# Shared four-bank PSUM pool for projections and transposes, split start-up of the first body and the weights, and a halved tail for the last body

A Trainium2 kernel in raw Bass, reviewed for correctness before it was run.

## The reference

~~~python
import numpy as np
import jax
import jax.numpy as jnp
def _softmax(x, axis=-1):
    return jax.nn.softmax(x, axis=axis)
def _gelu(x):
    return jax.nn.gelu(x, approximate=True)
def _silu(x):
    return jax.nn.silu(x)
def _sigmoid(x):
    return jax.nn.sigmoid(x)
def _layernorm(x, axis=-1, eps=1e-05):
    m = jnp.mean(x, axis=axis, keepdims=True)
    v = jnp.var(x, axis=axis, keepdims=True)
    return (x - m) / jnp.sqrt(v + eps)
def _scatter_add(tgt, idx, src, axis=0):
    return tgt.at[idx].add(src)
def _segment_sum(src, seg, n):
    return jax.ops.segment_sum(src, seg, n)
kernel_name = 'mk_rec_standalone_d1_rec_r8_585824'
def setup_inputs(seed: int=0):
    np.random.seed(seed)
    _w = jnp.asarray
    def _rec_inputs():
        import jax
        import jax.numpy as jnp
        _rk = jax.random.key(seed)
        r_x = -0.000154596 + 0.999967 * jax.random.normal(jax.random.fold_in(_rk, 1), (2048, 64, 128), jnp.float32)
        return r_x
    r_x = _rec_inputs()
    def _L0_rec_setup():
        import jax, jax.numpy as jnp
        import numpy as np
        B, F, E = (2048, 64, 128)
        ATT_D, HEADS = (32, 4)
        def _split_heads(t):
            b, f, _ = t.shape
            return t.reshape(b, f, HEADS, ATT_D).transpose(2, 0, 1, 3)
        key = jax.random.key(seed)
        k0, k1, k2, k3, k4 = jax.random.split(key, 5)
        return {'x': jax.random.normal(k0, (B, F, E), dtype=jnp.float32), 'W_query': jax.random.normal(k1, (E, ATT_D * HEADS), dtype=jnp.float32) * 0.05, 'W_key': jax.random.normal(k2, (E, ATT_D * HEADS), dtype=jnp.float32) * 0.05, 'W_value': jax.random.normal(k3, (E, ATT_D * HEADS), dtype=jnp.float32) * 0.05, 'W_res': jax.random.normal(k4, (E, ATT_D * HEADS), dtype=jnp.float32) * 0.05}
    _L0_rec_all = _L0_rec_setup()
    _L0_rec_in = {k: v for k, v in _L0_rec_all.items() if k in ('W_query', 'W_key', 'W_value', 'W_res')}
    del _L0_rec_all
    return {'r_x': r_x, 'L0_rec_W_query': _L0_rec_in['W_query'], 'L0_rec_W_key': _L0_rec_in['W_key'], 'L0_rec_W_value': _L0_rec_in['W_value'], 'L0_rec_W_res': _L0_rec_in['W_res']}
def reference(r_x, L0_rec_W_query, L0_rec_W_key, L0_rec_W_value, L0_rec_W_res):
    import jax
    import jax.numpy as jnp
    def _L0_rec_ref(x, W_query, W_key, W_value, W_res):
        import jax, jax.numpy as jnp
        import numpy as np
        B, F, E = (2048, 64, 128)
        ATT_D, HEADS = (32, 4)
        def _split_heads(t):
            b, f, _ = t.shape
            return t.reshape(b, f, HEADS, ATT_D).transpose(2, 0, 1, 3)
        q = _split_heads(jnp.einsum('bfe,ed->bfd', x, W_query))
        k = _split_heads(jnp.einsum('bfe,ed->bfd', x, W_key))
        v = _split_heads(jnp.einsum('bfe,ed->bfd', x, W_value))
        scores = jnp.einsum('hbqd,hbkd->hbqk', q, k)
        attn = jax.nn.softmax(scores, axis=-1)
        out = jnp.einsum('hbqk,hbkd->hbqd', attn, v)
        out = out.transpose(1, 2, 0, 3).reshape(x.shape[0], x.shape[1], HEADS * ATT_D)
        out = out + jnp.einsum('bfe,ed->bfd', x, W_res)
        return jax.nn.relu(out)
    y = _L0_rec_ref(r_x, L0_rec_W_query, L0_rec_W_key, L0_rec_W_value, L0_rec_W_res)
    return y
_drawn_inputs = setup_inputs
def setup_inputs(seed=0):
    import zlib
    import numpy as np
    out = dict(_drawn_inputs(seed))
    spreads = {}
    factors = {}
    for name, (base, spread) in spreads.items():
        noise = np.random.default_rng([zlib.crc32(name.encode()), seed]).standard_normal(out[name].shape)
        drawn = base * np.exp(spread * noise) if base else spread * noise
        out[name] = jnp.asarray(drawn.astype(out[name].dtype))
    for name, factor in factors.items():
        out[name] = (out[name] * factor).astype(out[name].dtype)
    return out
~~~

## The kernel before

This version passed the check below.

~~~python
from contextlib import ExitStack
import concourse.bass as bass
from concourse import mybir
F32 = mybir.dt.float32
F32R = mybir.dt.float32r
ALU = mybir.AluOpType
ACT = mybir.ActivationFunctionType
AX_X = mybir.AxisListType.X
P = 128
HEADS = 4
D = 32
F = 64
BLK = 32
PAIRS = 2
SEQS = 2
TILES = 8
HALF = 2
GROUPS = TILES // HALF
BANK = 512
TOK = TILES * P
GTOK = HALF * P
QTOK = BANK
VW = D + 1
RING = 4
PAIR = 2
def attention_program(nc, x, w_query, w_key, w_value, w_res, out):
    B, _, E = x.shape
    COLS = HEADS * D
    assert E == P and COLS == P and x.shape[1] == F and F * SEQS == P
    N = B // (SEQS * TILES)
    assert N * SEQS * TILES == B and N % RING == 0 and N > 2 * RING
    x_blocks = x.rearrange("(n u s) (g t) (b i) -> n b t (u s g) i", u=TILES, s=SEQS, t=BLK, i=BLK)
    out_bodies = out.rearrange("(n u s) f e -> n (s f) u e", u=TILES, s=SEQS)
    with ExitStack() as ctx:
        def sb(name, shape, dt=F32):
            return ctx.enter_context(nc.sbuf_tensor(name, shape, dt))
        def banks(name, n=1):
            return ctx.enter_context(nc.psum_tensor(name, [P, n * BANK], F32))
        def sem(name):
            return ctx.enter_context(nc.semaphore(name))
        ident = sb("ident", [P, P])
        w_raw = sb("w_raw", [P, 4, COLS])
        w_hi = sb("w_hi", [P, 4, COLS], F32R)
        w_lo = sb("w_lo", [P, 4, COLS], F32R)
        x_in = sb("x_in", [P, 2, TOK])
        x_t = sb("x_t", [P, TOK])
        x_hi = [sb(f"x_hi{n}", [P, TOK], F32R) for n in range(PAIR)]
        x_lo = [sb(f"x_lo{n}", [P, TOK], F32R) for n in range(PAIR)]
        y = sb("y", [P, 2, TILES, COLS])
        qk = sb("qk", [P, 2, TOK])
        vr = [sb(f"vr{n}", [P, 4, GROUPS, HALF, PAIRS, VW]) for n in range(RING)]
        v_diag = [sb(f"v_diag{n}", [P, SEQS, GROUPS, HALF, PAIRS, 2, VW]) for n in range(2)]
        row_max = sb("row_max", [P, HEADS * TILES])
        shifted = [sb(f"shifted{n}", [P, TILES, HEADS, F]) for n in range(2)]
        probs_t = sb("probs_t", [P, GROUPS, HALF * PAIRS, P])
        inv_sum = sb("inv_sum", [P, TILES, HEADS])
        attn = sb("attn", [P, 2, TILES, HEADS, D])
        ps_so = banks("ps_so", HEADS)
        ps_qk, ps_vr = banks("ps_qk"), banks("ps_vr")
        ps_pt = [banks(f"ps_pt{n}") for n in range(2)]
        w_loaded = sem("w_loaded")
        x_loaded = [sem(f"x_loaded{n}") for n in range(2)]
        y_stored = [sem(f"y_stored{n}") for n in range(2)]
        ident_zero, ident_ready = sem("ident_zero"), sem("ident_ready")
        ones_ready, diag_zero = sem("ones_ready"), sem("diag_zero")
        whi_ready, wlo_ready = sem("whi_ready"), sem("wlo_ready")
        xt_done, xhi_ready, xlo_ready = sem("xt_done"), sem("xhi_ready"), sem("xlo_ready")
        s_done, max_ready, shifted_ready = sem("s_done"), sem("max_ready"), sem("shifted_ready")
        v_moved = sem("v_moved")
        o_done, inv_ready, attn_ready, y_ready = sem("o_done"), sem("inv_ready"), sem("attn_ready"), sem("y_ready")
        qk_done, qk_ready = sem("qk_done"), sem("qk_ready")
        vr_done, vr_ready = sem("vr_done"), sem("vr_ready")
        pt_done, pt_ready, sum_ready = sem("pt_done"), sem("pt_ready"), sem("sum_ready")
        block = ctx.enter_context(nc.Block())
        def run(step):
            for i in range(N + 2):
                step(i, i % RING)
        def run_looped(engine, step):
            for i in range(PAIR):
                step(i, i)
            with engine.Fori(1, N // PAIR - 1) as ring:
                for n in range(PAIR):
                    step(ring * PAIR + n, n)
            for i in range(N - PAIR, N + 1):
                step(i, i % PAIR)
        def has(i):
            return not isinstance(i, int) or 0 <= i < N
        def upto(i, g):
            return i * GROUPS + g + 1
        def halves(i, a):
            return i * 2 + a + 1
        def dma_count(i, n, each):
            return (i - n % 2) * (8 * each) + 16 * each
        @block.sync
        def _(sp):
            def load(i, n):
                for b in range(E // BLK):
                    sp.dma_start(x_in[b * BLK:(b + 1) * BLK, n % 2].rearrange("t (c i) -> t c i", i=BLK),
                                 x_blocks[i, b]).then_inc(x_loaded[n % 2], 16)
            def step(i, n):
                if has(i + 4):
                    sp.wait_ge(xt_done, i + 3)
                    load(i + 4, n)
                if has(i - 2):
                    sp.wait_ge(y_ready, i - 1)
                    sp.dma_start(out_bodies[i - 2], y[:, n % 2]).then_inc(y_stored[n % 2], 16)
            for i in range(4):
                if i >= 2:
                    sp.wait_ge(xt_done, i - 1)
                load(i, i)
            run(step)
            for n in range(2):
                sp.wait_ge(y_stored[n], 8 * N)
        @block.gpsimd
        def _(pool):
            def add_residual(i, n):
                pool.wait_ge(attn_ready, i + 1)
                if has(i - 2):
                    pool.wait_ge(y_stored[n % 2], dma_count(i - 2, n, 1))
                for b in range(2):
                    tiles, groups = slice(b * TILES // 2, (b + 1) * TILES // 2), slice(b * GROUPS // 2, (b + 1) * GROUPS // 2)
                    nc.gpsimd.tensor_tensor(
                        y[:, n % 2, tiles].rearrange("k u (p j d) -> k j (u p) d", j=2, d=D),
                        attn[:, n % 2, tiles].rearrange("k u (p j) d -> k j (u p) d", j=2),
                        vr[n][:, 2:4, groups, :, :, 0:D].rearrange("k j a t p d -> k j (a t p) d"),
                        ALU.add).then_inc(sum_ready, 1)
            def move_values(i, n, b):
                groups = slice(b * GROUPS // 2, (b + 1) * GROUPS // 2)
                pool.wait_ge(vr_ready, upto(i, b * 2 + 1))
                if has(i - 2):
                    pool.wait_ge(o_done, i - 1)
                if b == 1 and has(i - 2):
                    pool.wait_ge(sum_ready, halves(i - 2, 1))
                for j in range(2):
                    for m, seq in enumerate((1 - j, j)):
                        nc.gpsimd.tensor_copy(
                            v_diag[n % 2][j * F:(j + 1) * F, seq, groups, :, :, j].rearrange("k a t p d -> k (a t p) d"),
                            vr[n][seq * F:(seq + 1) * F, j, groups].rearrange("k a t p d -> k (a t p) d"),
                        ).then_inc(v_moved, 1)
                        if m == 0 or j == 1:
                            pool.wait_ge(v_moved, i * 8 + b * 4 + j * 2 + m + 1)
            def step(i, n):
                if has(i + 1):
                    move_values(i + 1, (n + 1) % RING, 0)
                if has(i - 1):
                    add_residual(i - 1, (n + 3) % RING)
                if has(i + 1):
                    move_values(i + 1, (n + 1) % RING, 1)
            nc.gpsimd.memset(ident[:, :], 0.0).then_inc(ident_zero, 1)
            for n in range(RING):
                last = nc.gpsimd.memset(vr[n][:, :, :, :, :, :], 1.0)
            last.then_inc(ones_ready, 1)
            for n in range(2):
                last = nc.gpsimd.memset(v_diag[n][:, :, :, :, :, :, :], 0.0)
            last.then_inc(diag_zero, 1)
            pool.wait_ge(diag_zero, 1)
            pool.wait_ge(ident_zero, 1)
            nc.gpsimd.affine_select(out=ident[:, :], in_=ident[:, :], compare_op=ALU.not_equal, fill=1.0, base=0,
                                    pattern=[[-1, P]], channel_multiplier=1).then_inc(ident_ready, 1)
            for b in range(2):
                move_values(0, 0, b)
            run(step)
        @block.tensor
        def _(pe):
            def project_qk(i, n, m, g):
                pe.wait_ge(xlo_ready, i + 1)
                if m + g > 0 or has(i - 1):
                    pe.wait_ge(qk_ready, upto(i, m * 2 + g) - 1)
                tok = slice(g * QTOK, (g + 1) * QTOK)
                nc.tensor.matmul(ps_qk[:, :], w_hi[:, m, :], x_hi[n % PAIR][:, tok], start=True, stop=False)
                nc.tensor.matmul(ps_qk[:, :], w_lo[:, m, :], x_hi[n % PAIR][:, tok], start=False, stop=False)
                nc.tensor.matmul(ps_qk[:, :], w_hi[:, m, :], x_lo[n % PAIR][:, tok], start=False,
                                 stop=True).then_inc(qk_done, 1)
            def project_vr(i, n, a):
                if a > 0 or has(i - 1):
                    pe.wait_ge(vr_ready, upto(i, a) - 1)
                w_vr_hi = w_hi[:, 2:4, :].rearrange("p w c -> p (w c)")
                w_vr_lo = w_lo[:, 2:4, :].rearrange("p w c -> p (w c)")
                for t in range(HALF):
                    ps = ps_vr[:, t * 2 * COLS:(t + 1) * 2 * COLS]
                    tok = slice((a * HALF + t) * P, (a * HALF + t + 1) * P)
                    nc.tensor.matmul(ps, x_hi[n % PAIR][:, tok], w_vr_hi, start=True, stop=False)
                    nc.tensor.matmul(ps, x_hi[n % PAIR][:, tok], w_vr_lo, start=False, stop=False)
                    last = nc.tensor.matmul(ps, x_lo[n % PAIR][:, tok], w_vr_hi, start=False, stop=True)
                last.then_inc(vr_done, 1)
            def score(i):
                for u in range(TILES):
                    for s in range(SEQS):
                        for h in range(HEADS):
                            rows, at = slice(h * D, (h + 1) * D), h * BANK + u * F
                            tok = slice((u * SEQS + s) * F, (u * SEQS + s + 1) * F)
                            last = nc.tensor.matmul(ps_so[s * F:(s + 1) * F, at:at + F], qk[rows, 0, tok],
                                                    qk[rows, 1, tok], start=True, stop=True)
                last.then_inc(s_done, 1)
            def transpose_shifted(i, n, a):
                if a >= 2 or has(i - 1):
                    pe.wait_ge(pt_ready, upto(i, a) - 2)
                for t in range(HALF):
                    for p in range(PAIRS):
                        c = t * PAIRS + p
                        pair = shifted[n % 2][:, a * HALF + t, p * 2:p * 2 + 2, :].rearrange("q j f -> q (j f)")
                        last = nc.tensor.transpose(ps_pt[a % 2][:, c * P:(c + 1) * P], pair, ident[:, :])
                last.then_inc(pt_done, 1)
            def weigh_values(i, n):
                for a in range(GROUPS):
                    for t in range(HALF):
                        for p in range(PAIRS):
                            for s in range(SEQS):
                                at = a * BANK + (t * PAIRS + p) * 2 * VW
                                last = nc.tensor.matmul(
                                    ps_so[s * F:(s + 1) * F, at:at + 2 * VW],
                                    probs_t[:, a, t * PAIRS + p, s * F:(s + 1) * F],
                                    v_diag[n % 2][:, s, a, t, p].rearrange("k j d -> k (j d)"), start=True, stop=True)
                last.then_inc(o_done, 1)
            def step(i, n):
                if has(i):
                    if has(i - 2):
                        pe.wait_ge(attn_ready, i - 1)
                    if has(i - 1):
                        pe.wait_ge(shifted_ready, i)
                    pe.wait_ge(qk_ready, upto(i, 3))
                    score(i)
                else:
                    pe.wait_ge(shifted_ready, N)
                    pe.wait_ge(attn_ready, i - 1)
                if has(i - 1):
                    transpose_shifted(i - 1, n + 1, 0)
                if has(i + 1):
                    project_qk(i + 1, n + 1, 0, 0)
                if has(i - 1):
                    transpose_shifted(i - 1, n + 1, 1)
                if has(i + 1):
                    project_vr(i + 1, n + 1, 0)
                if has(i - 1):
                    transpose_shifted(i - 1, n + 1, 2)
                if has(i + 1):
                    project_qk(i + 1, n + 1, 0, 1)
                if has(i - 1):
                    transpose_shifted(i - 1, n + 1, 3)
                if has(i + 1):
                    project_vr(i + 1, n + 1, 1)
                    project_qk(i + 1, n + 1, 1, 0)
                if has(i - 1):
                    pe.wait_ge(v_moved, (i - 1) * 8 + 8)
                    if has(i):
                        pe.wait_ge(shifted_ready, i + 1)
                    pe.wait_ge(pt_ready, upto(i - 1, 3))
                    weigh_values(i - 1, n + 1)
                if has(i + 1):
                    project_vr(i + 1, n + 1, 2)
                    project_qk(i + 1, n + 1, 1, 1)
                    project_vr(i + 1, n + 1, 3)
            pe.wait_ge(ident_ready, 1)
            pe.wait_ge(wlo_ready, 1)
            for a in range(GROUPS):
                project_qk(0, 0, a // 2, a % 2)
                project_vr(0, 0, a)
            run_looped(pe, step)
        @block.scalar
        def _(act):
            def copy_qk(i, m, g):
                act.wait_ge(qk_done, upto(i, m * 2 + g))
                if has(i - 1):
                    act.wait_ge(s_done, i)
                nc.scalar.copy(qk[:, m, g * QTOK:(g + 1) * QTOK], ps_qk[:, :]).then_inc(qk_ready, 1)
            def copy_vr(i, n, a):
                act.wait_ge(vr_done, upto(i, a))
                if has(i - 4):
                    act.wait_ge(v_moved, (i - 4) * 8 + 8)
                    act.wait_ge(sum_ready, halves(i - 4, 1))
                nc.scalar.copy(
                    vr[n][:, :, a, :, :, 0:D],
                    ps_vr[:, :].rearrange("k (t j p d) -> k j t p d", t=HALF, j=4, p=PAIRS)).then_inc(vr_ready, 1)
            def clip(i, n):
                act.wait_ge(sum_ready, halves(i, 1))
                nc.scalar.activation(y[:, n % 2].rearrange("k t c -> k (t c)"), y[:, n % 2].rearrange("k t c -> k (t c)"),
                                     ACT.Relu).then_inc(y_ready, 1)
            def exp_pt(i, a):
                act.wait_ge(pt_done, upto(i, a))
                if has(i - 1):
                    act.wait_ge(o_done, i)
                nc.scalar.activation(probs_t[:, a].rearrange("p c q -> p (c q)"), ps_pt[a % 2][:, :],
                                     ACT.Exp).then_inc(pt_ready, 1)
            def step(i, n):
                if has(i - 1):
                    exp_pt(i - 1, 0)
                if has(i + 1):
                    copy_qk(i + 1, 0, 0)
                if has(i - 1):
                    exp_pt(i - 1, 1)
                if has(i + 1):
                    copy_vr(i + 1, (n + 1) % RING, 0)
                if has(i - 1):
                    exp_pt(i - 1, 2)
                if has(i + 1):
                    copy_qk(i + 1, 0, 1)
                if has(i - 1):
                    exp_pt(i - 1, 3)
                if has(i + 1):
                    copy_vr(i + 1, (n + 1) % RING, 1)
                    copy_qk(i + 1, 1, 0)
                if has(i - 2):
                    clip(i - 2, n)
                if has(i + 1):
                    copy_vr(i + 1, (n + 1) % RING, 2)
                    copy_qk(i + 1, 1, 1)
                    copy_vr(i + 1, (n + 1) % RING, 3)
            for w, weight in enumerate((w_query, w_key)):
                act.dma_start(w_raw[:, w, :], weight).then_inc(w_loaded, 16)
            for w, weight in ((2, w_value), (3, w_res)):
                for j in range(2):
                    act.dma_start(w_raw[:, w, j * F:(j + 1) * F].rearrange("e (p d) -> e p d", p=PAIRS),
                                  weight.rearrange("e (p j d) -> e j p d", p=PAIRS, j=2)[:, j]).then_inc(w_loaded, 16)
            act.wait_ge(w_loaded, 96)
            nc.scalar.copy(w_hi[:, :, :], w_raw[:, :, :]).then_inc(whi_ready, 1)
            act.wait_ge(ones_ready, 1)
            for a in range(GROUPS):
                copy_qk(0, a // 2, a % 2)
                copy_vr(0, 0, a)
            run(step)
        @block.vector
        def _(dve):
            def transpose_x(i, n):
                dve.wait_ge(x_loaded[n % 2], dma_count(i, n, 4))
                if has(i - 1):
                    dve.wait_ge(xlo_ready, i)
                nc.vector.transpose(x_t[:, :], x_in[:, n % 2]).then_inc(xt_done, 1)
                dve.wait_ge(xt_done, i + 1)
                if has(i - 2):
                    dve.wait_ge(vr_done, upto(i - 2, 3))
                nc.vector.tensor_copy(x_hi[n % PAIR][:, :], x_t[:, :]).then_inc(xhi_ready, 1)
            def rest_of_x(i, n):
                dve.wait_ge(xhi_ready, i + 1)
                nc.vector.tensor_tensor(x_lo[n % PAIR][:, :], x_t[:, :], x_hi[n % PAIR][:, :].bitcast(F32),
                                        ALU.subtract).then_inc(xlo_ready, 1)
            def shift_scores(i, n):
                scores = ps_so[:, :].rearrange("q (h u f) -> q h u f", h=HEADS, f=F)
                dve.wait_ge(s_done, i + 1)
                nc.vector.reduce_max(row_max[:, :].rearrange("q (h u) -> q h u", h=HEADS), scores,
                                     AX_X).then_inc(max_ready, 1)
                dve.wait_ge(max_ready, i + 1)
                if has(i - 2):
                    dve.wait_ge(pt_done, upto(i - 2, 3))
                nc.vector.tensor_tensor(shifted[n % 2][:, :].rearrange("q u h f -> q h u f"), scores,
                                        row_max[:, :].rearrange("q (h u) -> q h u", h=HEADS).unsqueeze(3)
                                        .to_broadcast([P, HEADS, TILES, F]),
                                        ALU.subtract).then_inc(shifted_ready, 1)
            def normalize(i, n):
                heads = ps_so[:, :].rearrange("q (a c) -> q a c", c=BANK)[:, :, 0:HALF * HEADS * VW]
                heads = heads.rearrange("q a (m d) -> q a m d", d=VW)
                inv = inv_sum[:, :, :].rearrange("q (a t) h -> q a (t h)", t=HALF)
                dve.wait_ge(o_done, i + 1)
                nc.vector.reciprocal(inv, heads[:, :, :, D]).then_inc(inv_ready, 1)
                dve.wait_ge(inv_ready, i + 1)
                if has(i - 2):
                    dve.wait_ge(sum_ready, halves(i - 2, 1))
                nc.vector.tensor_tensor(
                    attn[:, n % 2].rearrange("q (a t) h d -> q a (t h) d", t=HALF), heads[:, :, :, 0:D],
                    inv.unsqueeze(3).to_broadcast([P, GROUPS, HALF * HEADS, D]),
                    ALU.mult).then_inc(attn_ready, 1)
            def step(i, n):
                if has(i):
                    shift_scores(i, n)
                if has(i + 2):
                    transpose_x(i + 2, (n + 2) % RING)
                if has(i - 1):
                    normalize(i - 1, n + 1)
                if has(i + 2):
                    rest_of_x(i + 2, (n + 2) % RING)
            dve.wait_ge(whi_ready, 1)
            nc.vector.tensor_tensor(w_lo[:, :, :], w_raw[:, :, :], w_hi[:, :, :].bitcast(F32),
                                    ALU.subtract).then_inc(wlo_ready, 1)
            for i in range(2):
                transpose_x(i, i)
                rest_of_x(i, i)
            run(step)
_INS = ["r_x", "L0_rec_W_query", "L0_rec_W_key", "L0_rec_W_value", "L0_rec_W_res"]
def kernel(**inputs):
    import numpy as _np
    import concourse.bacc as _bacc
    from concourse import mybir as _mybir
    from concourse.bass_utils import run_bass_kernel_spmd as _run
    nc = _bacc.Bacc("TRN2", target_bir_lowering=False, num_devices=1)
    arrays, args = {}, []
    for name in _INS:
        a = _np.ascontiguousarray(inputs[name])
        arrays[f"in_{name}_dram"] = a
        args.append(nc.dram_tensor(f"in_{name}_dram", a.shape, _mybir.dt.from_np(a.dtype), kind="ExternalInput").ap())
    shape = inputs["r_x"].shape
    out = nc.dram_tensor("out_0_dram", shape, _mybir.dt.float32, kind="ExternalOutput").ap()
    attention_program(nc, *args, out)
    r = _run(nc, [arrays], core_ids=[0])
    return r.results[0]["out_0_dram"]
~~~

## The change

The change merges the separate query/key, value/residual and transpose PSUM tensors into one four-bank tensor, `ps_ev`. Each bank passes in turn from transpose to query/key projection to value/residual projection, so the PE can run several groups ahead of ScalarE. Start-up is shortened by splitting the weight load and the first body's x preparation into halves. The drain is shortened by putting the second-to-last outputs in `ps_ev` and the last transposes in `ps_so`, and by normalizing, adding, clipping and storing the last body in two halves.

~~~diff
--- before.py
+++ after.py
@@ -55,16 +55,17 @@
         probs_t = sb("probs_t", [P, GROUPS, HALF * PAIRS, P])
         inv_sum = sb("inv_sum", [P, TILES, HEADS])
         attn = sb("attn", [P, 2, TILES, HEADS, D])
         ps_so = banks("ps_so", HEADS)
-        ps_qk, ps_vr = banks("ps_qk"), banks("ps_vr")
-        ps_pt = [banks(f"ps_pt{n}") for n in range(2)]
-        w_loaded = sem("w_loaded")
+        ps_ev = banks("ps_ev", GROUPS)
+        wqk_loaded, wvr_loaded = sem("wqk_loaded"), sem("wvr_loaded")
         x_loaded = [sem(f"x_loaded{n}") for n in range(2)]
         y_stored = [sem(f"y_stored{n}") for n in range(2)]
         ident_zero, ident_ready = sem("ident_zero"), sem("ident_ready")
         ones_ready, diag_zero = sem("ones_ready"), sem("diag_zero")
         whi_ready, wlo_ready = sem("whi_ready"), sem("wlo_ready")
+        x0_t, x0_hi, x0_lo = sem("x0_t"), sem("x0_hi"), sem("x0_lo")
+        o_half, attn_half, y_half = sem("o_half"), sem("attn_half"), sem("y_half")
         xt_done, xhi_ready, xlo_ready = sem("xt_done"), sem("xhi_ready"), sem("xlo_ready")
         s_done, max_ready, shifted_ready = sem("s_done"), sem("max_ready"), sem("shifted_ready")
         v_moved = sem("v_moved")
         o_done, inv_ready, attn_ready, y_ready = sem("o_done"), sem("inv_ready"), sem("attn_ready"), sem("y_ready")
@@ -86,8 +87,16 @@
         def has(i):
             return not isinstance(i, int) or 0 <= i < N
         def upto(i, g):
             return i * GROUPS + g + 1
+        def is_body(i, body):
+            return isinstance(i, int) and i == body
+        def bank(ps, b):
+            return ps[:, b * BANK:(b + 1) * BANK]
+        def transposed_at(i, a):
+            return bank(ps_so if is_body(i, N - 1) else ps_ev, a)
+        def outputs_at(i):
+            return ps_ev if is_body(i, N - 2) else ps_so
         def halves(i, a):
             return i * 2 + a + 1
         def dma_count(i, n, each):
             return (i - n % 2) * (8 * each) + 16 * each
@@ -98,27 +107,38 @@
                     sp.dma_start(x_in[b * BLK:(b + 1) * BLK, n % 2].rearrange("t (c i) -> t c i", i=BLK),
                                  x_blocks[i, b]).then_inc(x_loaded[n % 2], 16)
             def step(i, n):
                 if has(i + 4):
-                    sp.wait_ge(xt_done, i + 3)
+                    sp.wait_ge(xt_done, i + 2)
                     load(i + 4, n)
-                if has(i - 2):
+                if is_body(i - 2, N - 1):
+                    for b in range(2):
+                        tiles = slice(b * TILES // 2, (b + 1) * TILES // 2)
+                        sp.wait_ge(y_half, b + 1)
+                        sp.dma_start(out_bodies[i - 2][:, tiles], y[:, n % 2, tiles]).then_inc(y_stored[n % 2], 16)
+                elif has(i - 2):
                     sp.wait_ge(y_ready, i - 1)
                     sp.dma_start(out_bodies[i - 2], y[:, n % 2]).then_inc(y_stored[n % 2], 16)
-            for i in range(4):
-                if i >= 2:
-                    sp.wait_ge(xt_done, i - 1)
-                load(i, i)
+            load(0, 0)
+            sp.wait_ge(wqk_loaded, 32)
+            load(1, 1)
+            sp.wait_ge(x0_t, 2)
+            load(2, 2)
+            sp.wait_ge(xt_done, 1)
+            load(3, 3)
             run(step)
-            for n in range(2):
-                sp.wait_ge(y_stored[n], 8 * N)
+            sp.wait_ge(y_stored[0], 8 * N)
+            sp.wait_ge(y_stored[1], 8 * N + 16)
         @block.gpsimd
         def _(pool):
             def add_residual(i, n):
-                pool.wait_ge(attn_ready, i + 1)
+                if not is_body(i, N - 1):
+                    pool.wait_ge(attn_ready, i + 1)
                 if has(i - 2):
                     pool.wait_ge(y_stored[n % 2], dma_count(i - 2, n, 1))
                 for b in range(2):
+                    if is_body(i, N - 1):
+                        pool.wait_ge(attn_half, b + 1)
                     tiles, groups = slice(b * TILES // 2, (b + 1) * TILES // 2), slice(b * GROUPS // 2, (b + 1) * GROUPS // 2)
                     nc.gpsimd.tensor_tensor(
                         y[:, n % 2, tiles].rearrange("k u (p j d) -> k j (u p) d", j=2, d=D),
                         attn[:, n % 2, tiles].rearrange("k u (p j) d -> k j (u p) d", j=2),
@@ -145,40 +165,49 @@
                 if has(i - 1):
                     add_residual(i - 1, (n + 3) % RING)
                 if has(i + 1):
                     move_values(i + 1, (n + 1) % RING, 1)
+            for n in range(RING):
+                last = nc.gpsimd.memset(vr[n][:, :, :, :, :, D:VW], 1.0)
+            last.then_inc(ones_ready, 1)
             nc.gpsimd.memset(ident[:, :], 0.0).then_inc(ident_zero, 1)
-            for n in range(RING):
-                last = nc.gpsimd.memset(vr[n][:, :, :, :, :, :], 1.0)
-            last.then_inc(ones_ready, 1)
+            pool.wait_ge(ident_zero, 1)
+            nc.gpsimd.affine_select(out=ident[:, :], in_=ident[:, :], compare_op=ALU.not_equal, fill=1.0, base=0,
+                                    pattern=[[-1, P]], channel_multiplier=1).then_inc(ident_ready, 1)
             for n in range(2):
                 last = nc.gpsimd.memset(v_diag[n][:, :, :, :, :, :, :], 0.0)
             last.then_inc(diag_zero, 1)
             pool.wait_ge(diag_zero, 1)
-            pool.wait_ge(ident_zero, 1)
-            nc.gpsimd.affine_select(out=ident[:, :], in_=ident[:, :], compare_op=ALU.not_equal, fill=1.0, base=0,
-                                    pattern=[[-1, P]], channel_multiplier=1).then_inc(ident_ready, 1)
+            pool.wait_ge(ones_ready, 1)
             for b in range(2):
                 move_values(0, 0, b)
             run(step)
         @block.tensor
         def _(pe):
-            def project_qk(i, n, m, g):
-                pe.wait_ge(xlo_ready, i + 1)
-                if m + g > 0 or has(i - 1):
-                    pe.wait_ge(qk_ready, upto(i, m * 2 + g) - 1)
+            def project_qk(i, n, q):
+                g, m = q // 2, q % 2
+                if is_body(i, 0):
+                    pe.wait_ge(x0_lo, g + 1)
+                else:
+                    pe.wait_ge(xlo_ready, i)
+                if is_body(i, 1):
+                    pe.wait_ge(vr_ready, q + 1)
+                elif not is_body(i, 0):
+                    pe.wait_ge(pt_ready, upto(i - 2, q))
                 tok = slice(g * QTOK, (g + 1) * QTOK)
-                nc.tensor.matmul(ps_qk[:, :], w_hi[:, m, :], x_hi[n % PAIR][:, tok], start=True, stop=False)
-                nc.tensor.matmul(ps_qk[:, :], w_lo[:, m, :], x_hi[n % PAIR][:, tok], start=False, stop=False)
-                nc.tensor.matmul(ps_qk[:, :], w_hi[:, m, :], x_lo[n % PAIR][:, tok], start=False,
+                ps = bank(ps_ev, q)
+                nc.tensor.matmul(ps, w_hi[:, m, :], x_hi[n % PAIR][:, tok], start=True, stop=False)
+                nc.tensor.matmul(ps, w_lo[:, m, :], x_hi[n % PAIR][:, tok], start=False, stop=False)
+                nc.tensor.matmul(ps, w_hi[:, m, :], x_lo[n % PAIR][:, tok], start=False,
                                  stop=True).then_inc(qk_done, 1)
             def project_vr(i, n, a):
-                if a > 0 or has(i - 1):
-                    pe.wait_ge(vr_ready, upto(i, a) - 1)
+                if is_body(i, 0):
+                    pe.wait_ge(wlo_ready, 2)
+                pe.wait_ge(qk_ready, upto(i, a))
                 w_vr_hi = w_hi[:, 2:4, :].rearrange("p w c -> p (w c)")
                 w_vr_lo = w_lo[:, 2:4, :].rearrange("p w c -> p (w c)")
                 for t in range(HALF):
-                    ps = ps_vr[:, t * 2 * COLS:(t + 1) * 2 * COLS]
+                    ps = bank(ps_ev, a)[:, t * 2 * COLS:(t + 1) * 2 * COLS]
                     tok = slice((a * HALF + t) * P, (a * HALF + t + 1) * P)
                     nc.tensor.matmul(ps, x_hi[n % PAIR][:, tok], w_vr_hi, start=True, stop=False)
                     nc.tensor.matmul(ps, x_hi[n % PAIR][:, tok], w_vr_lo, start=False, stop=False)
                     last = nc.tensor.matmul(ps, x_lo[n % PAIR][:, tok], w_vr_hi, start=False, stop=True)
@@ -192,26 +221,32 @@
                             last = nc.tensor.matmul(ps_so[s * F:(s + 1) * F, at:at + F], qk[rows, 0, tok],
                                                     qk[rows, 1, tok], start=True, stop=True)
                 last.then_inc(s_done, 1)
             def transpose_shifted(i, n, a):
-                if a >= 2 or has(i - 1):
-                    pe.wait_ge(pt_ready, upto(i, a) - 2)
+                if is_body(i, 0) and a == 0:
+                    pe.wait_ge(ident_ready, 1)
+                if has(i + 1):
+                    pe.wait_ge(vr_ready, upto(i + 1, a))
                 for t in range(HALF):
                     for p in range(PAIRS):
                         c = t * PAIRS + p
                         pair = shifted[n % 2][:, a * HALF + t, p * 2:p * 2 + 2, :].rearrange("q j f -> q (j f)")
-                        last = nc.tensor.transpose(ps_pt[a % 2][:, c * P:(c + 1) * P], pair, ident[:, :])
+                        last = nc.tensor.transpose(transposed_at(i, a)[:, c * P:(c + 1) * P], pair, ident[:, :])
                 last.then_inc(pt_done, 1)
             def weigh_values(i, n):
                 for a in range(GROUPS):
+                    if not has(i + 2):
+                        pe.wait_ge(pt_ready, upto(i, a))
                     for t in range(HALF):
                         for p in range(PAIRS):
                             for s in range(SEQS):
                                 at = a * BANK + (t * PAIRS + p) * 2 * VW
                                 last = nc.tensor.matmul(
-                                    ps_so[s * F:(s + 1) * F, at:at + 2 * VW],
+                                    outputs_at(i)[s * F:(s + 1) * F, at:at + 2 * VW],
                                     probs_t[:, a, t * PAIRS + p, s * F:(s + 1) * F],
                                     v_diag[n % 2][:, s, a, t, p].rearrange("k j d -> k (j d)"), start=True, stop=True)
+                    if is_body(i, N - 1) and a == 1:
+                        last.then_inc(o_half, 1)
                 last.then_inc(o_done, 1)
             def step(i, n):
                 if has(i):
                     if has(i - 2):
@@ -221,117 +256,119 @@
                     pe.wait_ge(qk_ready, upto(i, 3))
                     score(i)
                 else:
                     pe.wait_ge(shifted_ready, N)
-                    pe.wait_ge(attn_ready, i - 1)
-                if has(i - 1):
-                    transpose_shifted(i - 1, n + 1, 0)
-                if has(i + 1):
-                    project_qk(i + 1, n + 1, 0, 0)
-                if has(i - 1):
-                    transpose_shifted(i - 1, n + 1, 1)
-                if has(i + 1):
+                if is_body(i, 0):
+                    for a in range(1, GROUPS):
+                        project_vr(0, 0, a)
+                if has(i - 1):
+                    for a in range(GROUPS):
+                        transpose_shifted(i - 1, n + 1, a)
+                if has(i + 1):
+                    for q in range(GROUPS):
+                        project_qk(i + 1, n + 1, q)
                     project_vr(i + 1, n + 1, 0)
                 if has(i - 1):
-                    transpose_shifted(i - 1, n + 1, 2)
-                if has(i + 1):
-                    project_qk(i + 1, n + 1, 0, 1)
-                if has(i - 1):
-                    transpose_shifted(i - 1, n + 1, 3)
-                if has(i + 1):
-                    project_vr(i + 1, n + 1, 1)
-                    project_qk(i + 1, n + 1, 1, 0)
-                if has(i - 1):
                     pe.wait_ge(v_moved, (i - 1) * 8 + 8)
-                    if has(i):
+                    if has(i + 1):
                         pe.wait_ge(shifted_ready, i + 1)
-                    pe.wait_ge(pt_ready, upto(i - 1, 3))
+                        pe.wait_ge(pt_ready, upto(i - 1, 3))
                     weigh_values(i - 1, n + 1)
                 if has(i + 1):
-                    project_vr(i + 1, n + 1, 2)
-                    project_qk(i + 1, n + 1, 1, 1)
-                    project_vr(i + 1, n + 1, 3)
-            pe.wait_ge(ident_ready, 1)
+                    for a in range(1, GROUPS):
+                        project_vr(i + 1, n + 1, a)
             pe.wait_ge(wlo_ready, 1)
-            for a in range(GROUPS):
-                project_qk(0, 0, a // 2, a % 2)
-                project_vr(0, 0, a)
+            for q in range(GROUPS):
+                project_qk(0, 0, q)
+            project_vr(0, 0, 0)
             run_looped(pe, step)
         @block.scalar
         def _(act):
-            def copy_qk(i, m, g):
-                act.wait_ge(qk_done, upto(i, m * 2 + g))
+            def copy_qk(i, q):
+                g, m = q // 2, q % 2
+                act.wait_ge(qk_done, upto(i, q))
                 if has(i - 1):
                     act.wait_ge(s_done, i)
-                nc.scalar.copy(qk[:, m, g * QTOK:(g + 1) * QTOK], ps_qk[:, :]).then_inc(qk_ready, 1)
+                nc.scalar.copy(qk[:, m, g * QTOK:(g + 1) * QTOK], bank(ps_ev, q)).then_inc(qk_ready, 1)
             def copy_vr(i, n, a):
                 act.wait_ge(vr_done, upto(i, a))
                 if has(i - 4):
                     act.wait_ge(v_moved, (i - 4) * 8 + 8)
                     act.wait_ge(sum_ready, halves(i - 4, 1))
                 nc.scalar.copy(
                     vr[n][:, :, a, :, :, 0:D],
-                    ps_vr[:, :].rearrange("k (t j p d) -> k j t p d", t=HALF, j=4, p=PAIRS)).then_inc(vr_ready, 1)
+                    bank(ps_ev, a).rearrange("k (t j p d) -> k j t p d", t=HALF, j=4, p=PAIRS)).then_inc(vr_ready, 1)
             def clip(i, n):
                 act.wait_ge(sum_ready, halves(i, 1))
                 nc.scalar.activation(y[:, n % 2].rearrange("k t c -> k (t c)"), y[:, n % 2].rearrange("k t c -> k (t c)"),
                                      ACT.Relu).then_inc(y_ready, 1)
+            def clip_half(i, n, b):
+                tiles = y[:, n % 2, b * TILES // 2:(b + 1) * TILES // 2].rearrange("k t c -> k (t c)")
+                act.wait_ge(sum_ready, halves(i, b))
+                nc.scalar.activation(tiles, tiles, ACT.Relu).then_inc(y_half, 1)
             def exp_pt(i, a):
                 act.wait_ge(pt_done, upto(i, a))
                 if has(i - 1):
                     act.wait_ge(o_done, i)
-                nc.scalar.activation(probs_t[:, a].rearrange("p c q -> p (c q)"), ps_pt[a % 2][:, :],
+                nc.scalar.activation(probs_t[:, a].rearrange("p c q -> p (c q)"), transposed_at(i, a),
                                      ACT.Exp).then_inc(pt_ready, 1)
             def step(i, n):
-                if has(i - 1):
-                    exp_pt(i - 1, 0)
-                if has(i + 1):
-                    copy_qk(i + 1, 0, 0)
-                if has(i - 1):
-                    exp_pt(i - 1, 1)
-                if has(i + 1):
+                if is_body(i, 0):
+                    for a in range(1, GROUPS):
+                        copy_vr(0, 0, a)
+                if has(i - 1):
+                    for a in range(GROUPS):
+                        exp_pt(i - 1, a)
+                if has(i + 1):
+                    for q in range(GROUPS):
+                        copy_qk(i + 1, q)
                     copy_vr(i + 1, (n + 1) % RING, 0)
-                if has(i - 1):
-                    exp_pt(i - 1, 2)
-                if has(i + 1):
-                    copy_qk(i + 1, 0, 1)
-                if has(i - 1):
-                    exp_pt(i - 1, 3)
-                if has(i + 1):
-                    copy_vr(i + 1, (n + 1) % RING, 1)
-                    copy_qk(i + 1, 1, 0)
-                if has(i - 2):
+                if is_body(i - 2, N - 1):
+                    for b in range(2):
+                        clip_half(i - 2, n, b)
+                elif has(i - 2):
                     clip(i - 2, n)
                 if has(i + 1):
-                    copy_vr(i + 1, (n + 1) % RING, 2)
-                    copy_qk(i + 1, 1, 1)
-                    copy_vr(i + 1, (n + 1) % RING, 3)
+                    for a in range(1, GROUPS):
+                        copy_vr(i + 1, (n + 1) % RING, a)
             for w, weight in enumerate((w_query, w_key)):
-                act.dma_start(w_raw[:, w, :], weight).then_inc(w_loaded, 16)
+                act.dma_start(w_raw[:, w, :], weight).then_inc(wqk_loaded, 16)
             for w, weight in ((2, w_value), (3, w_res)):
                 for j in range(2):
                     act.dma_start(w_raw[:, w, j * F:(j + 1) * F].rearrange("e (p d) -> e p d", p=PAIRS),
-                                  weight.rearrange("e (p j d) -> e j p d", p=PAIRS, j=2)[:, j]).then_inc(w_loaded, 16)
-            act.wait_ge(w_loaded, 96)
-            nc.scalar.copy(w_hi[:, :, :], w_raw[:, :, :]).then_inc(whi_ready, 1)
+                                  weight.rearrange("e (p j d) -> e j p d", p=PAIRS, j=2)[:, j]).then_inc(wvr_loaded, 16)
+            act.wait_ge(wqk_loaded, 32)
+            nc.scalar.copy(w_hi[:, 0:2, :], w_raw[:, 0:2, :]).then_inc(whi_ready, 1)
+            act.wait_ge(wvr_loaded, 64)
+            nc.scalar.copy(w_hi[:, 2:4, :], w_raw[:, 2:4, :]).then_inc(whi_ready, 1)
             act.wait_ge(ones_ready, 1)
-            for a in range(GROUPS):
-                copy_qk(0, a // 2, a % 2)
-                copy_vr(0, 0, a)
+            for q in range(GROUPS):
+                copy_qk(0, q)
+            copy_vr(0, 0, 0)
             run(step)
         @block.vector
         def _(dve):
             def transpose_x(i, n):
                 dve.wait_ge(x_loaded[n % 2], dma_count(i, n, 4))
-                if has(i - 1):
-                    dve.wait_ge(xlo_ready, i)
+                if is_body(i, 1):
+                    dve.wait_ge(x0_lo, 2)
+                else:
+                    dve.wait_ge(xlo_ready, i - 1)
                 nc.vector.transpose(x_t[:, :], x_in[:, n % 2]).then_inc(xt_done, 1)
-                dve.wait_ge(xt_done, i + 1)
+                dve.wait_ge(xt_done, i)
                 if has(i - 2):
                     dve.wait_ge(vr_done, upto(i - 2, 3))
                 nc.vector.tensor_copy(x_hi[n % PAIR][:, :], x_t[:, :]).then_inc(xhi_ready, 1)
+            def first_x(a):
+                tok = slice(a * QTOK, (a + 1) * QTOK)
+                nc.vector.transpose(x_t[:, tok], x_in[:, 0, tok]).then_inc(x0_t, 1)
+                dve.wait_ge(x0_t, a + 1)
+                nc.vector.tensor_copy(x_hi[0][:, tok], x_t[:, tok]).then_inc(x0_hi, 1)
+                dve.wait_ge(x0_hi, a + 1)
+                nc.vector.tensor_tensor(x_lo[0][:, tok], x_t[:, tok], x_hi[0][:, tok].bitcast(F32),
+                                        ALU.subtract).then_inc(x0_lo, 1)
             def rest_of_x(i, n):
-                dve.wait_ge(xhi_ready, i + 1)
+                dve.wait_ge(xhi_ready, i)
                 nc.vector.tensor_tensor(x_lo[n % PAIR][:, :], x_t[:, :], x_hi[n % PAIR][:, :].bitcast(F32),
                                         ALU.subtract).then_inc(xlo_ready, 1)
             def shift_scores(i, n):
                 scores = ps_so[:, :].rearrange("q (h u f) -> q h u f", h=HEADS, f=F)
@@ -345,9 +382,9 @@
                                         row_max[:, :].rearrange("q (h u) -> q h u", h=HEADS).unsqueeze(3)
                                         .to_broadcast([P, HEADS, TILES, F]),
                                         ALU.subtract).then_inc(shifted_ready, 1)
             def normalize(i, n):
-                heads = ps_so[:, :].rearrange("q (a c) -> q a c", c=BANK)[:, :, 0:HALF * HEADS * VW]
+                heads = outputs_at(i)[:, :].rearrange("q (a c) -> q a c", c=BANK)[:, :, 0:HALF * HEADS * VW]
                 heads = heads.rearrange("q a (m d) -> q a m d", d=VW)
                 inv = inv_sum[:, :, :].rearrange("q (a t) h -> q a (t h)", t=HALF)
                 dve.wait_ge(o_done, i + 1)
                 nc.vector.reciprocal(inv, heads[:, :, :, D]).then_inc(inv_ready, 1)
@@ -357,23 +394,47 @@
                 nc.vector.tensor_tensor(
                     attn[:, n % 2].rearrange("q (a t) h d -> q a (t h) d", t=HALF), heads[:, :, :, 0:D],
                     inv.unsqueeze(3).to_broadcast([P, GROUPS, HALF * HEADS, D]),
                     ALU.mult).then_inc(attn_ready, 1)
+            def normalize_half(i, n, b):
+                groups = slice(b * GROUPS // 2, (b + 1) * GROUPS // 2)
+                heads = ps_so[:, :].rearrange("q (a c) -> q a c", c=BANK)[:, groups, 0:HALF * HEADS * VW]
+                heads = heads.rearrange("q a (m d) -> q a m d", d=VW)
+                inv = inv_sum[:, :, :].rearrange("q (a t) h -> q a (t h)", t=HALF)[:, groups]
+                if b == 0:
+                    dve.wait_ge(o_half, 1)
+                    dve.wait_ge(sum_ready, halves(i - 2, 1))
+                else:
+                    dve.wait_ge(o_done, i + 1)
+                nc.vector.reciprocal(inv, heads[:, :, :, D]).then_inc(inv_ready, 1)
+                dve.wait_ge(inv_ready, i + 1 + b)
+                nc.vector.tensor_tensor(
+                    attn[:, n % 2].rearrange("q (a t) h d -> q a (t h) d", t=HALF)[:, groups], heads[:, :, :, 0:D],
+                    inv.unsqueeze(3).to_broadcast([P, GROUPS // 2, HALF * HEADS, D]),
+                    ALU.mult).then_inc(attn_half, 1)
             def step(i, n):
                 if has(i):
                     shift_scores(i, n)
                 if has(i + 2):
                     transpose_x(i + 2, (n + 2) % RING)
-                if has(i - 1):
+                if is_body(i - 1, N - 1):
+                    for b in range(2):
+                        normalize_half(i - 1, n + 1, b)
+                elif has(i - 1):
                     normalize(i - 1, n + 1)
                 if has(i + 2):
                     rest_of_x(i + 2, (n + 2) % RING)
-            dve.wait_ge(whi_ready, 1)
-            nc.vector.tensor_tensor(w_lo[:, :, :], w_raw[:, :, :], w_hi[:, :, :].bitcast(F32),
-                                    ALU.subtract).then_inc(wlo_ready, 1)
-            for i in range(2):
-                transpose_x(i, i)
-                rest_of_x(i, i)
+            def split_weights(w, count):
+                dve.wait_ge(whi_ready, count)
+                nc.vector.tensor_tensor(w_lo[:, w, :], w_raw[:, w, :], w_hi[:, w, :].bitcast(F32),
+                                        ALU.subtract).then_inc(wlo_ready, 1)
+            split_weights(slice(0, 2), 1)
+            dve.wait_ge(x_loaded[0], 64)
+            first_x(0)
+            first_x(1)
+            split_weights(slice(2, 4), 2)
+            transpose_x(1, 1)
+            rest_of_x(1, 1)
             run(step)
 _INS = ["r_x", "L0_rec_W_query", "L0_rec_W_key", "L0_rec_W_value", "L0_rec_W_res"]
 def kernel(**inputs):
     import numpy as _np
~~~

## The check

The check is the build for the chip, then a run in the instruction-level simulator with its race detector on. The run must end, and the outputs must be finite and agree with the reference within bounds. The ways it can end:

A. it passes
B. a data race: two accesses to the same memory (SBUF, PSUM or DRAM) that nothing orders, a PSUM bank conflict among them
C. a semaphore race: a wait that different increments can meet, or an increment or clear that is not ordered with a wait and can change what the wait sees
D. deadlock or hang: instructions wait on each other for ever, whether the build finds the cycle, the simulator stops, or the run times out
E. NaN or inf turns up in an output or on the way
F. wrong values: finite, but they differ from the reference by more than the check allows
G. a read of memory that was never written or still holds another tile's data, or an access out of bounds
H. the build refuses the kernel: no space, an operand or instruction that the hardware rules do not allow, or a check of the builder such as low-precision accumulation
I. the chip stops the program with an error

## The review, before the run

Here N = 128, with four groups per body.

**`ps_ev` bank a, steady state.**
- Transposes of body i-1 wait `vr_ready, upto(i + 1, a)` (with that function's own i), so `copy_vr` has left the bank.
- `project_qk(i+1, q)` waits `pt_ready, upto(i - 2, q)`, which in step terms is the exp of body i-1.
- `project_vr` waits `qk_ready, upto(i, a)`.
- Body 1 waits `vr_ready, q + 1` instead, because step 0 has no transposes.
- Every handover between PE and ScalarE is per bank. Four plus four banks fill PSUM exactly.

**Tail banks.**
- Step N-1 writes the outputs of N-2 to `ps_ev` bank a after `pt_ready, upto(i, a)`, while VectorE may still read the scores in `ps_so`.
- Step N waits `shifted_ready, N` before transposing into `ps_so`. It overwrites bank a only after that bank's exp.
- `o_half` is raised by the last matmul of a == 1, so VectorE reads banks 0 and 1 while the PE writes 2 and 3. This is safe.

**Counts.**
- `xt_done`, `xhi_ready` and `xlo_ready` now start at body 1. Waits of `i + 2` (SP), `i`, `i` and `i - 1` match.
- `x_in` slot 0 is reloaded after `x0_t, 2`, and slot 1 after `xt_done, 1`.
- `vr_done` still reaches 4 for body 0: one in the preamble and three in step 0.
- `inv_ready` is N-1 before the tail, and the tail waits for N and N+1.
- `y_stored[1]` ends at 64·16 + 16 = 8N + 16.
- `y_ready` is needed only to N-1.

**Deadlock.** PE step i needs exps that need `o_done` of step i-1. The clip in ScalarE step i needs Pool step i-1. DVE step i needs `vr_done, upto(i, 3)`, issued at the end of PE step i-1, or after `score(0)` in step 0. No cycle was found. The dynamic PE loop covers bodies 2 to N-3, so every `is_body` special case falls in static code.

**Initialisation and shapes.**
- `vr` now gets ones only in column D. Columns 0:D of each half's groups are written by its two `copy_vr` calls before Pool reads them, and Pool waits `ones_ready`.
- The strided memset folds to 64 elements of step 33.
- Halved slices of `attn`, `vr`, `y` and `inv_sum` agree: tiles 0–3 are groups 0–1. Slot parity is 1 on every engine.

**Numerics.** The same three-term split and the same max shift are used. No change.

**Least trusted: `inv_sum` at the last body.** There is one `inv_sum` buffer.
- Before the change, step N of the PE ran `pe.wait_ge(attn_ready, i - 1)`. So `o_done` for body N-1 implied that the multiply of `normalize(N-2)` had finished reading `inv_sum`. That wait has been removed, since the outputs moved banks.
- `normalize_half(N-1, 0)` now waits `o_half, 1` and `sum_ready, halves(i - 2, 1)`, then its `reciprocal` overwrites groups 0–1 of `inv_sum`.
- `sum_ready` at halves(N-3, 1) proves only `attn_ready` N-2.
- `o_half` leads back through `v_moved`, `pt_ready`, `o_done` N-1 and `shifted_ready` N. All of these can be met before the multiply of body N-2 ends.
- Nothing but VectorE program order separates that read from this write.

The rest of the kernel orders same-engine reuse on VectorE by semaphore. `transpose_x` waits on `xlo_ready` or `x0_lo` before it overwrites `x_t`. `row_max`, and `inv_sum` on earlier bodies, are covered through the PE. That suggests the detector counts unsignalled reuse within one engine. If it accepts in-order write-after-read on VectorE, the version should pass. The values themselves should be right, since the engine runs in order.

Chances: A 0.41, B 0.47, C 0.04, D 0.02, E 0.01, F 0.02, G 0.01, H 0.02, I 0.00.

Forecast: B

## The result

The version failed with a data race.

~~~text
RaceCondition: Single-core race (core 0)
WRITE(inv_sum) without proper synchronization with prior op READ(inv_sum) which is DVE instruction #899, but this WRITE is only synchronized with DVE instructions through #898.
Prior Instruction I-12641 : DVE TensorTensor wait:S[sum_ready]>=250 out=[dt.float32@attn_set:[[2048, 128], [1, 1024]]] in=[dt.float32@ps_ev_set:[[2048, 128], [512, 4], [33, 8], [1, 32]], dt.float32@inv_sum_set:[[32, 128], [1, 32], [0, 32]]] op=AluOpType.mult  update:S[attn_ready]++1
Current Instruction I-12644 : DVE Reciprocal wait:S[sum_ready]>=252 out=[dt.float32@inv_sum_set:[[32, 128], [1, 16]]] in=[dt.float32@ps_so_set+32:[[2048, 128], [512, 2], [33, 8]]]  update:S[inv_ready]++1
~~~

## The repair

A later version passed the same check. Against the failing version:

~~~diff
--- before.py
+++ after.py
@@ -402,6 +402,7 @@
                 inv = inv_sum[:, :, :].rearrange("q (a t) h -> q a (t h)", t=HALF)[:, groups]
                 if b == 0:
                     dve.wait_ge(o_half, 1)
+                    dve.wait_ge(attn_ready, i)
                     dve.wait_ge(sum_ready, halves(i - 2, 1))
                 else:
                     dve.wait_ge(o_done, i + 1)
~~~

## Why

**The fault.** `inv_sum` is a single buffer, written by a reciprocal and read by a multiply for every body. No semaphore orders the multiply of body N-2 before the first reciprocal of body N-1. With N = 128 these are bodies 126 and 127.

The tool's two instructions are identified by their waits.
- The prior one waits `sum_ready` >= 250. In `normalize(126)`, `halves(i - 2, 1)` is 124·2 + 2 = 250. It reads `ps_ev` and 32 elements of `inv_sum`, and raises `attn_ready`.
- The current one waits 252. In `normalize_half(127, 0)` the same expression is 125·2 + 2 = 252. It writes 16 elements of `inv_sum`, which are groups 0 and 1.

The instruction number agrees. The following counts VectorE compute instructions from one:
- The preamble has 1 + 6 + 1 + 3 = 11.
- `shift_scores` gives 2·128 = 256.
- x preparation for bodies 2 to 127 gives 3·126 = 378.
- `normalize` for bodies 0 to 126 gives 2·127 = 254.

The total is 899, so #899 is the multiply of body 126 and #898 is its reciprocal.

**Why knowledge stops at #898.** VectorE itself waited for `inv_ready` at 127 before that multiply, which covers #898. What `normalize_half(127, 0)` waits for reaches no further.
- `o_half` comes from PE step 128, which waits `shifted_ready, N`. That is raised by #897, the last instruction of `shift_scores(127)`.
- `sum_ready` at 252 leads back to Pool's `attn_ready` wait for body 125, which is `attn_ready` at 126. Body 126 raises it to 127.

**What changed.** The old PE step N ran `pe.wait_ge(attn_ready, i - 1)`, which is `attn_ready` at 127. Every output matmul of body 127 came after it, so `o_done` implied that the multiply of body 126 had finished. The change deleted that wait. The outputs of body 126 now sit in `ps_ev`, so the PE no longer needs it to protect `ps_so`. The wait had also been ordering the reuse of `inv_sum`, and nothing replaced it. Earlier bodies keep their order, because the branch for `has(i)` still waits on `attn_ready`.

**The repair.** `dve.wait_ge(attn_ready, i)` with i = 127 is met only by the multiplies of bodies 0 to 126. The last increment is on the reported reader itself. The line is placed before the `b == 0` reciprocal and so also precedes the `b == 1` reciprocal in VectorE order. It adds the missing completion edge directly, so it cures the ordering the detector asked for. It cannot deadlock, since the awaited multiply stands earlier in the same VectorE stream and does not depend on body 127's normalization.

**Lines with no part in it.** The `o_half` wait protects the PSUM banks being read, and the `sum_ready` wait protects the `attn` slot. Both are correct and stay. The bank rotation in `ps_ev`, the split start-up and the half stores are untouched by the repair, and the repaired version passes with them.

**Not settled.** The runs do not show whether values would have been wrong without the wait, since the detector stopped the failing version first. Restoring the old PE wait should also order the accesses, but it would hold the PE back and is not run.

## On a chip

Harm on a chip is not shown and looks unlikely. The tensor engine page of the Trainium skill calls VectorE's queue strict FIFO, and its vector engine page reports stale data for an unsignalled same-engine read after a write, whereas this is a write after a read. By the code, the reciprocal rewrites elements 0 to 15, which the 1024-element multiply uses in its first half, so a collision would need a deep overlap of the two instructions.

## The review in hindsight

The review named the cause and the right letter. The deciding step was to treat the removed `pe.wait_ge(attn_ready, i - 1)` as something other buffers might lean on. It then followed each wait of `normalize_half` back to its origin: "`sum_ready` at halves(N-3, 1) proves only `attn_ready` N-2."

It left one question open, whether the detector accepts program order within VectorE. It argued from `transpose_x`, which waits on `xlo_ready` before rewriting `x_t`, a pure VectorE write after read that the kernel guards by semaphore. The run confirms that reading. No real flaw appears in the argument; the safe verdicts on banks and counts also stand, since the repaired version keeps those lines and passes.

## What to carry to other kernels

When a wait is deleted because the buffer it protected has moved, list every other buffer whose reuse was ordered through that wait, including single scratch buffers on a third engine. For each, trace the remaining waits back to the exact increment they prove and compare it with the last reader. This race detector does not take program order on VectorE as ordering a write after a read, so such reuse needs a wait that covers the read or an explicit drain, even within one engine.
